# A change to a kernel

A Trainium2 kernel in raw Bass. Each change is traced through the code before it is run; then its result is given, and at the end why.

## The inputs

From the reference program:

~~~python
kernel_name = 'mk_adaln_ffn_d2_seqx_r8_5d6784'
~~~

The reference program's inputs, by name, type and shape:

~~~text
x: float32 [128, 32, 512]
cond_128: float32 [128, 128]
fside_S_0: float32 [32]
L0_cond_W0: float32 [128, 128]
L0_cond_b0: float32 [128]
L0_cond_W1: float32 [128, 128]
L0_cond_b1: float32 [128]
L0_cond_W2: float32 [128, 8]
L0_cond_b2: float32 [8]
L0_cond_weight: float32 [8, 32, 32, 1]
L0_cond_bias_k: float32 [8, 32]
L0_ffn_W_up: float32 [512, 512]
L0_ffn_gate_w: float32 [4, 512]
L0_ffn_expert_bias: float32 [4]
L0_ffn_lora_A: float32 [4, 8, 512]
L0_ffn_lora_B: float32 [4, 512, 8]
L1_cond_weight: float32 [32, 8, 9]
L1_cond_c_weight: float32 [32, 128]
L1_ffn_W_base: float32 [512, 512]
L1_ffn_b_base: float32 [512]
L1_ffn_W_gate: float32 [8, 512]
L1_ffn_A: float32 [8, 16, 512]
L1_ffn_B: float32 [8, 512, 16]
~~~

## The kernel

This version passes the check below. Parts that the changes do not touch are left out, as marked.

~~~python
from contextlib import ExitStack
import concourse.bass as bass
from concourse import mybir
ALU = mybir.AluOpType
ACT = mybir.ActivationFunctionType
AX_X = mybir.AxisListType.X
F32 = mybir.dt.float32
F32R = mybir.dt.float32r
U32 = mybir.dt.uint32
P = 128
B = 128
C = 32
H = 512
SPT = P // C
NT = B // SPT
NQ = 4
NM = H // NQ
KC = H // P
E0, R0 = 4, 8
Z0 = E0 * R0
E1, R1 = 8, 16
KATT = 8
TAPS = 9
GROUPS = 4
GC = C // GROUPS
NP = 8
NB = H // NP
PADB = NB + 1
GP = 2
CG = C // GP
WIN = 2 * NP
PADT = TAPS + 2 * (NP - 1)
HALF = H // 2
L0W = H + Z0 + E0
L1W = HALF + P + E1
XQ = 16 * SPT
EARLY = 4 * P
SOON = 5
REST = 3
LOWEST = -3.4028234663852886e38
def adaln_ffn(nc, x, cond, fside, W0, b0, W1, b1, W2, b2, wmix, bias_k, w_up, gate_w,
              ebias, lora_a, lora_b, wconv, wctx, w_base, b_base, w_gate, a1, bb1, out):
    x_rows = x.rearrange("b c h -> (b c) h")
    out_rows = out.rearrange("b c h -> (b c) h")
    rows_dram = nc.dram_tensor("agg_rows", [B * C], F32, kind="Internal").ap()
    mix_dram = nc.dram_tensor("agg_mix", [B, C * C], F32, kind="Internal").ap()
    with ExitStack() as ctx:
        def sb(name, shape, dt=F32):
            return ctx.enter_context(nc.sbuf_tensor(name, shape, dt))
        def sem(name):
            return ctx.enter_context(nc.semaphore(name))
        def bank(name, banks=1):
            return ctx.enter_context(nc.psum_tensor(name, [P, banks, 512], F32))
        ps_mix, ps_conv, ps_turn, ps_ct = (bank(n) for n in ("ps_mix", "ps_conv", "ps_turn", "ps_ct"))
        ps_up, ps_base = bank("ps_up", 2), bank("ps_base", 2)
# ... lines 56 to 85 left out
        b1_hi, b1_lo = sb("b1_hi", [P, H], F32R), sb("b1_lo", [P, H], F32R)
# ... lines 87 to 107 left out
        xq = sb("xq", [P, GP, SPT, PADB])
        xq_hi, xq_lo = sb("xq_hi", [P, GP, SPT, PADB], F32R), sb("xq_lo", [P, GP, SPT, PADB], F32R)
# ... lines 110 to 114 left out
        hT_hi, hT_lo = sb("hT_hi", [P, P], F32R), sb("hT_lo", [P, P], F32R)
        ot = sb("ot", [P, 2, H])
# ... lines 117 to 123 left out
        xq_in, stored = [sem("xq_in0"), sem("xq_in1")], [sem("stored0"), sem("stored1")]
# ... lines 125 to 137 left out
        wmix_copied, lane_copied, lb_copied, b1_copied = (sem("wmix_copied"), sem("lane_copied"),
                                                          sem("lb_copied"), sem("b1_copied"))
        fill_done, fill_hi, fill_lo = sem("fill_done"), sem("fill_hi"), sem("fill_lo")
        basep_ready, a1p_ready, g1p_ready = sem("basep_ready"), sem("a1p_ready"), sem("g1p_ready")
        prod_done, gsum_done, mixw_done = sem("prod_done"), sem("gsum_done"), sem("mixw_done")
        mix_done, y32_done, yhi_done, ylo_done = sem("mix_done"), sem("y32_done"), sem("yhi_done"), sem("ylo_done")
        up_done, gate0_step, z_ready, zt_done, zT_ready = (sem("up_done"), sem("gate0_step"), sem("z_ready"),
                                                           sem("zt_done"), sem("zT_ready"))
        upgate_done, basegate_done = sem("upgate_done"), sem("basegate_done")
        in_wk, mixb_done, mixb_ready, mixb_out, mix_in = (sem("in_wk"), sem("mixb_done"), sem("mixb_ready"),
                                                          sem("mixb_out"), sem("mix_in"))
        mix_zero, xtp_done = sem("mix_zero"), sem("xtp_done")
        lb_done, x1_done, x1b_done = sem("lb_done"), sem("x1_done"), sem("x1b_done")
        xqhi_done, xqlo_done, ct_done = sem("xqhi_done"), sem("xqlo_done"), sem("ct_done")
        conv_done, c32_done, chi_done, clo_done = sem("conv_done"), sem("c32_done"), sem("chi_done"), sem("clo_done")
        c32b_done = sem("c32b_done")
        base_done, gate1_step, m81_ready, e2_ready, hw_done = (sem("base_done"), sem("gate1_step"), sem("m81_ready"),
                                                               sem("e2_ready"), sem("hw_done"))
        zhi_done, slots_ready = sem("zhi_done"), sem("slots_ready")
        ht_done, hthi_done, htlo_done = sem("ht_done"), sem("hthi_done"), sem("htlo_done")
        delta_done, out_done = sem("delta_done"), sem("out_done")
        fills = []
        def up_columns(w, q):
            return w[:, :, 0:H].rearrange("p k (j q m) -> p q k j m", j=2, q=NQ)[:, q]
        for q in range(NQ):
            fills.append(((in_up[q * 2 // NQ], 32), [wup_raw[:, q, k * P:(k + 1) * P] for k in range(KC)], KC, NM,
                          up_columns(up_hi, q), up_columns(up_lo, q)))
        ga = [ga_raw[:, k * P:(k + 1) * P] for k in range(KC)]
        fills.append(((in_small0, 64), ga, KC, Z0 + E0, up_hi[:, :, H:L0W], up_lo[:, :, H:L0W]))
        LB_FILL = len(fills)
        fills.append(((lb_copied, 1), [lb_rep[:, q].rearrange("m a e r -> m (a e r)")
                                        for q in range(NQ)], NQ, NM, None, None))
        for k in range(KC):
            cols = slice(k * P, (k + 1) * P)
            fills.append(((basep_ready, KC), [base_p[:, dc, cols] for dc in range(KC)], KC, P,
                          base_hi[:, k, :, 0:HALF].rearrange("m j (k d) -> m j k d", k=2),
                          base_lo[:, k, :, 0:HALF].rearrange("m j (k d) -> m j k d", k=2)))
        fills.append(((a1p_ready, 1), [a1_p[:, k * P:(k + 1) * P] for k in range(KC)], KC, P,
                      base_hi[:, :, 0, HALF:HALF + P], base_lo[:, :, 0, HALF:HALF + P]))
        fills.append(((b1_copied, 1), [b1m_t[:, q].rearrange("m e r -> m (e r)") for q in range(NQ)], NQ, NM,
                      b1_hi[:].rearrange("p (m q) -> p q m", q=NQ), b1_lo[:].rearrange("p (m q) -> p q m", q=NQ)))
        fills.append(((g1p_ready, 1), [g1_p[:, k * P:(k + 1) * P] for k in range(KC)], KC, E1,
                      base_hi[:, :, 0, HALF + P:L1W], base_lo[:, :, 0, HALF + P:L1W]))
        NF = len(fills)
        NF1 = LB_FILL + 1
        NF2 = NF1 + KC
        bank_of = [ps_up[:, 0], ps_up[:, 1], ps_base[:, 0], ps_base[:, 1], ps_ct[:, 0], ps_turn[:, 0],
                   ps_base[:, 0], ps_base[:, 1], ps_ct[:, 0], ps_conv[:, 0],
                   ps_base[:, 0], ps_base[:, 1], ps_ct[:, 0]]
        bank_free = [None, None, None, None, (wmix_ready, 1), None,
                     (fill_lo, 3), (fill_lo, 4), (fill_lo, 5), (ctx_ready, 1),
                     (fill_lo, 7), (fill_lo, 8), (fill_lo, 9)]
        assert len(bank_of) == len(bank_free) == NF
        def fill_bank(n, parts=P):
            _, _, cnt, width, hi, _ = fills[n]
            v = bank_of[n][0:parts, 0:cnt * width].rearrange("p (k d) -> p k d", k=cnt)
            if n == LB_FILL or n < NQ:
                v = v.rearrange("p k (j m) -> p k j m", j=2)
            elif len(hi.shape) == 4:
                v = v.rearrange("p (j k) d -> p j k d", j=2)
            return v
        def lora_columns(w):
            return w.rearrange("p (j q m) -> p q j m", j=2, q=NQ)
        def once(tile):
            return not isinstance(tile, int) or 0 <= tile < NT
        def soon(tile):
            return isinstance(tile, int) and tile < SOON
        def after(eng, sem, count):
            if not isinstance(count, int) or count > 0:
                eng.wait_ge(sem, count)
        FIRST, LAST = 4, NT - 2
        STEPS = NT + 2
        def iterate(eng, body):
            for i in range(FIRST):
                body(i, i % 2)
            with eng.Fori(FIRST // 2, LAST // 2) as pair:
                body(pair * 2, 0)
                body(pair * 2 + 1, 1)
            for i in range(LAST, STEPS):
                body(i, i % 2)
        def pair_count(i, par, off):
            return (i + (off - (par + off) % 2)) * 8 + 16
        def chunk_major(c, gp):
            return c[:].rearrange("m k (b g o) -> m g b k o", b=SPT, g=GP)[:, gp]
        def turned(gp):
            return ps_ct[:, 0, gp * HALF:(gp + 1) * HALF].rearrange("m (b k o) -> m b k o", b=SPT, k=KC)
        def conv_columns(w):
            return w[:].rearrange("k g b (p o) -> k (b p) g o", p=NP)
        def conv_turns():
            return ps_mix[:, 0].rearrange("k (s g o) -> k s g o", s=WIN, g=GP)
        def columns_of(x):
            return x.rearrange("p (m j r) -> p j r m", j=2, r=NQ)
        def shifted(j):
            return x1s[:, NQ:NP, 0:NB] if j == 0 else x1s[:, 0:NQ, 1:PADB]
        ps_of = (ps_conv, ps_mix)
        def mix_columns(half):
            return mix_b[:, :, half * C // 2:(half + 1) * C // 2].rearrange("b i o -> b o i")
        def move_x(eng, gp, b):
            eng.dma_start(xq[:, gp, b], x1s[b * C + gp * CG:b * C + (gp + 1) * CG]).then_inc(xq_in[gp], 16)
        block = ctx.enter_context(nc.Block())
        @block.sync
        def _(sp):
            def load_x(t, par):
                sp.dma_start(xt[:, par], x_rows[bass.ds(t * P, P), :]).then_inc(x_in[par], 16)
            def load_base(half):
                k2 = slice(half * KC // 2, (half + 1) * KC // 2)
                sp.dma_start(wbase_raw[:, k2], w_base.rearrange("(k p) h -> p k h", p=P)[:, k2])\
                    .then_inc(in_base[half], 16)
# ... lines 246 to 276 left out
            def body(i, par):
                if once(i):
                    if not isinstance(i, int) or i + 2 < NT:
                        if isinstance(i, int) and i == 0:
                            sp.wait_ge(xtp_done, 1)
                        sp.wait_ge(ylo_done, i + 1)
                        load_x(i + 2, par)
                    sp.wait_ge(x1_done, 2 * (i + 1))
                    for gp in range(GP):
                        for b in range(SPT // 2 + gp):
                            move_x(sp, gp, b)
                if isinstance(i, int) and i < REST:
                    part = (B * C - EARLY) // REST
                    cols = slice(EARLY + i * part, B * C if i == REST - 1 else EARLY + (i + 1) * part)
                    sp.dma_start(rows[:, cols], rows_dram[cols].partition_broadcast(P)).then_inc(rows_in[1], 16)
                if isinstance(i, int) and i == 1:
                    sp.wait_ge(mixb_ready, 2)
                    sp.dma_start(mix_dram, mix_b[:].rearrange("b i o -> b (i o)")).then_inc(mixb_out, 16)
                if isinstance(i, int) and i in (2, 3):
                    if i == 2:
                        sp.wait_ge(mixb_out, 16)
                        sp.wait_ge(mix_zero, 1)
                    for s in range((i - 2) * SPT // 2, (i - 1) * SPT // 2):
                        rows_s = slice(s * C, (s + 1) * C)
                        sp.dma_start(mix_all[rows_s, :, rows_s],
                                     mix_dram.rearrange("(t s) (i o) -> s i t o", s=SPT, o=C)[s]).then_inc(mix_in, 16)
                if once(i - 2):
                    sp.wait_ge(out_done, (i - 1) * 2)
                    sp.dma_start(out_rows[bass.ds((i - 2) * P, P), :], ot[:, par]).then_inc(stored[par], 16)
            iterate(sp, body)
            for par in range(2):
                sp.wait_ge(stored[par], 16 * (NT // 2))
        @block.gpsimd
        def _(pool):
            pool.memset(ident[:], 0.0).then_inc(ident_zero, 1)
            pool.wait_ge(ident_zero, 1)
            pool.affine_select(out=ident[:], in_=ident[:], compare_op=ALU.not_equal, fill=1.0, base=0,
                               pattern=[[-1, P]], channel_multiplier=1).then_inc(ident_ready, 1)
            pool.dma_start(ga_raw[0:Z0], lora_a.rearrange("e r h -> (e r) h")).then_inc(in_small0, 16)
            pool.dma_start(ga_raw[Z0:Z0 + E0], gate_w).then_inc(in_small0, 16)
            for j in range(2):
                pool.dma_start(lb_raw[j * NB:(j + 1) * NB].rearrange("m e q r -> m e (q r)"),
                               lora_b.rearrange("e (m j q) r -> j m e (q r)", j=2, q=NQ)[j]).then_inc(in_small0, 16)
            pool.dma_start(wconv_s[:], wconv.rearrange("o i k -> o (i k)")).then_inc(in_conv, 16)
            pool.iota(iota8[:], [[1, E1]], base=0, channel_multiplier=0,
                      allow_small_or_imprecise_dtypes=True).then_inc(consts_ready, 1)
            pool.iota(iota_e[:], [[1, E0], [0, R0]], base=0, channel_multiplier=0,
                      allow_small_or_imprecise_dtypes=True).then_inc(consts_ready, 1)
            pool.memset(x1s[:], 0.0).then_inc(consts_ready, 1)
            pool.memset(mix_all[:], 0.0).then_inc(mix_zero, 1)
            def make_prod(t):
                after(pool, gsum_done, t * 2)
                pool.tensor_tensor(prod[:], wmix_t[:], att_b[:, bass.ds(t, 1), :].to_broadcast([P, C, KATT]),
                                   ALU.mult).then_inc(prod_done, 1)
            def order_x(t, par):
                pool.tensor_copy(xtp[:, par].rearrange("p (j r m) -> p j r m", j=2, r=NQ), columns_of(xt[:, par]))\
                    .then_inc(xtp_done, 1)
# ... lines 334 to 343 left out
            def order_rows(to, w, done):
                for half in range(2):
                    cols = slice(half * HALF, (half + 1) * HALF)
                    cp = pool.tensor_copy(to[:, cols].rearrange("d (a k m) -> d a k m", a=2, k=NQ),
                                          w[:, cols].rearrange("d (m k a) -> d a k m", a=2, k=NQ))
                cp.then_inc(done, 1)
            pool.wait_ge(in_base[0], 16)
            for dc in range(KC // 2):
                order_rows(base_p[:, dc], wbase_raw[:, dc], basep_ready)
            pool.wait_ge(y32_done, 1)
            pool.wait_ge(yhi_done, 1)
            pool.tensor_tensor(y_lo[:], y32[:], y_hi[:], ALU.subtract).then_inc(ylo_done, 1)
            pool.wait_ge(in_base[1], 16)
            for dc in range(KC // 2, KC):
                order_rows(base_p[:, dc], wbase_raw[:, dc], basep_ready)
            make_prod(2)
            pool.wait_ge(x_in[0], 16)
            order_x(0, 0)
            pool.wait_ge(in_a1, 16)
            order_rows(a1_p, a1_raw, a1p_ready)
            pool.wait_ge(in_gate, 16)
            order_rows(g1_p, g1_raw, g1p_ready)
            pool.wait_ge(in_b1, 16)
            pool.tensor_copy(b1m_t[:], b1m_raw[:].rearrange("m e q r -> m q e r")).then_inc(b1_copied, 1)
            def body(i, par):
                if once(i - 1):
                    for gp in range(GP):
                        pool.wait_ge(xqhi_done, 2 * i - 1 + gp)
                        pool.wait_ge(xq_in[gp], i * XQ)
                        pool.tensor_tensor(xq_lo[:, gp], xq[:, gp], xq_hi[:, gp], ALU.subtract)\
                            .then_inc(xqlo_done, 1)
                    if isinstance(i, int) and i == 1:
                        pool.wait_ge(in_rows, 32)
                    if once(i + 1):
                        pool.wait_ge(x_in[1 - par], (i + par) * 8 + 16)
                    pool.wait_ge(x1_done, 2 * i)
                    after(pool, out_done, (i - 2) * 2)
                    for j in range(2):
                        pool.tensor_tensor(columns_of(x1b[:, 1 - par])[:, j], shifted(j), columns_of(bbase_s[:])[:, j],
                                           ALU.add).then_inc(x1b_done, 1)
                if isinstance(i, int) and i + 3 < SOON:
                    make_prod(i + 3)
                if once(i + 1):
                    if not once(i - 1):
                        pool.wait_ge(x_in[1 - par], 16)
                    order_x(i + 1, 1 - par)
                if once(i + 1):
                    pool.wait_ge(y32_done, i + 2)
                    pool.wait_ge(yhi_done, i + 2)
                    pool.tensor_tensor(y_lo[:], y32[:], y_hi[:], ALU.subtract).then_inc(ylo_done, 1)
            iterate(pool, body)
        @block.scalar
        def _(act):
# ... lines 397 to 410 left out
            def high_part(n):
                act.wait_ge(fill_done, n + 1)
                if n == LB_FILL:
                    v = fill_bank(n, 3 * Z0)
                    act.activation(lora_columns(lb_w[0:2 * Z0]), v[0:2 * Z0], ACT.Copy).then_inc(fill_hi, 1)
                    act.activation(lora_columns(lb_tmp[2 * Z0:]), v[2 * Z0:], ACT.Copy).then_inc(fill_hi, 1)
                else:
                    act.activation(fills[n][4], fill_bank(n), ACT.Copy).then_inc(fill_hi, 1)
            def x_high(i, gp):
                act.wait_ge(xq_in[gp], i * XQ)
                after(act, conv_done, 2 * i - 3 + gp)
                act.activation(xq_hi[:, gp], xq[:, gp], ACT.Copy).then_inc(xqhi_done, 1)
            def z_high(t):
                act.wait_ge(zt_done, t + 1)
                act.activation(zT[:], ps_turn[0:3 * Z0, 0, 0:P], ACT.Copy).then_inc(zhi_done, 1)
            def conv_out(t):
                act.wait_ge(conv_done, 2 * t + 1)
                after(act, ct_done, 2 * t - 1)
                for b in range(SPT):
                    cols = slice(b * NB, (b + 1) * NB)
                    act.activation(c32[:, 0, cols], ps_of[0][:, 0, cols], ACT.Identity,
                                   bias=biasT[:, 0, bass.ds(t * SPT + b, 1)]).then_inc(c32_done, 1)
            def y_high(t):
                act.wait_ge(y32_done, t + 1)
                act.activation(y_hi[:], y32[:], ACT.Copy).then_inc(yhi_done, 1)
# ... lines 436 to 450 left out
            def body(i, par):
                if once(i - 1):
                    x_high(i, 0)
                if once(i - 2):
                    act.wait_ge(m81_ready, i - 1)
                    act.activation(e2[:], m81[:, 0:1], ACT.Exp, bias=m81[:, 1:2], scale=-1.0).then_inc(e2_ready, 1)
                if once(i - 1):
                    x_high(i, 1)
                if once(i - 2):
                    act.wait_ge(ht_done, i - 1)
                    act.activation(hT_hi[:], ps_turn[:, 0, 0:P], ACT.Copy).then_inc(hthi_done, 1)
                if isinstance(i, int) and i == 0:
                    high_part(NF1)
                    high_part(NF1 + 1)
                if once(i - 1):
                    conv_out(i - 1)
                if once(i):
                    z_high(i)
                if isinstance(i, int) and i == 0:
                    for n in range(NF1 + 2, NF2):
                        high_part(n)
                    y_high(1)
                if once(i - 1):
                    act.wait_ge(ct_done, i * 2)
                    for gp in range(GP):
                        act.activation(chunk_major(c_hi, gp), turned(gp), ACT.Copy).then_inc(chi_done, 1)
                if once(i):
                    act.wait_ge(x1_done, 2 * (i + 1))
                    for gp in range(GP):
                        for b in range(SPT // 2 + gp, SPT):
                            move_x(act, gp, b)
                if once(i + 1) and once(i - 1):
                    y_high(i + 1)
                if isinstance(i, int) and i == 0:
                    for n in range(NF2, NF):
                        high_part(n)
                    act.wait_ge(mixb_done, 1)
                    act.activation(mix_columns(0), ps_conv[:, 0].rearrange("b (o i) -> b o i", i=C), ACT.Copy)\
                        .then_inc(mixb_ready, 1)
            iterate(act, body)
        @block.vector
        def _(dve):
            dve.wait_ge(ident_ready, 1)
            dve.tensor_reduce(quad[:], ident[:].rearrange("p (j r) -> p j r", j=SPT), AX_X, ALU.add)\
                .then_inc(masks_ready, 1)
            dve.tensor_reduce(lane4[:], ident[:].rearrange("p (t j) -> p j t", j=SPT), AX_X, ALU.add)\
                .then_inc(masks_ready, 1)
            dve.tensor_reduce(tile_of[:], ident[:].rearrange("p (t j) -> p t j", j=SPT), AX_X, ALU.add)\
                .then_inc(masks_ready, 1)
            dve.tensor_reduce(group_of[:], ident[0:C, 0:C].rearrange("p (g r) -> p g r", g=GROUPS), AX_X, ALU.add)\
                .then_inc(masks_ready, 1)
            dve.wait_ge(masks_ready, 4)
            dve.tensor_tensor(parity_of[:], group_of[:, 0:GP], group_of[:, GP:GROUPS], ALU.add).then_inc(masks_ready, 1)
            dve.memset(gl0[:], LOWEST).then_inc(masks_ready, 1)
            dve.memset(taps[:], 0.0).then_inc(taps_zero, 1)
            def low_part(n):
                dve.wait_ge(fill_hi, n + 1 + (n >= LB_FILL))
                if n == LB_FILL:
                    dve.tensor_tensor(lora_columns(lb_w[2 * Z0:]), fill_bank(n, 3 * Z0)[2 * Z0:],
                                      lora_columns(lb_tmp[2 * Z0:]), ALU.subtract).then_inc(fill_lo, 1)
                else:
                    dve.tensor_tensor(fills[n][5], fill_bank(n), fills[n][4], ALU.subtract).then_inc(fill_lo, 1)
            def mix_sums(t, half):
                if half == 0:
                    dve.wait_ge(prod_done, t + 1)
                    after(dve, mixw_done, t * 2)
                o2 = slice(half * C // 2, (half + 1) * C // 2)
                dve.tensor_reduce(gsum[:, o2], prod[:, o2], AX_X, ALU.add).then_inc(gsum_done, 1)
            def mix_blocks(t, half):
                if half == 0:
                    dve.wait_ge(gsum_done, t * 2 + 2)
                    after(dve, mix_done, t)
                b2 = slice(half * SPT // 2, (half + 1) * SPT // 2)
                dve.tensor_tensor(mix_w[:, b2], gsum[:].unsqueeze(1).to_broadcast([P, SPT // 2, C]),
                                  quad[:, b2].unsqueeze(2).to_broadcast([P, SPT // 2, C]), ALU.mult)\
                    .then_inc(mixw_done, 1)
            def y_sum(t):
                if isinstance(t, int) and t == EARLY // P:
                    dve.wait_ge(rows_in[1], 16 * REST)
                dve.wait_ge(mix_done, t + 1)
                after(dve, ylo_done, t)
                dve.tensor_tensor(y32[:], ps_mix[:, 0].rearrange("p (k r) -> p k r", k=KC),
                                  rows[:, bass.ds(t * P, P)].unsqueeze(1).to_broadcast([P, KC, P]),
                                  ALU.add).then_inc(y32_done, 1)
# ... lines 535 to 546 left out
            dve.wait_ge(att_step, 2)
            dve.tensor_scalar(negm[:], mx[:], -1.0, None, ALU.mult).then_inc(att_step, 1)
            dve.wait_ge(exp_done, 1)
            dve.reciprocal(exrec[:], exsum[:]).then_inc(att_step, 1)
            dve.wait_ge(att_step, 4)
            dve.tensor_scalar(att[:], ex[:], exrec[:, 0:1], None, ALU.mult).then_inc(att_step, 1)
            dve.wait_ge(att_step, 5)
            dve.wait_ge(masks_ready, 6)
# ... lines 555 to 578 left out
            dve.tensor_copy(wctxT[:], ps_conv[:, 0, 0:C].rearrange("p (g o) -> p g o", g=GP).unsqueeze(2)
                            .to_broadcast([P, GP, NP, CG])).then_inc(wctx_copied, 1)
            low_part(2)
            dve.wait_ge(rows_in[0], 16)
# ... lines 583 to 587 left out
            dve.tensor_tensor(biasT[:], ps_conv[:, 0, 0:GP * B].rearrange("p (g b) -> p g b", g=GP),
                              fside_s[:].unsqueeze(2).to_broadcast([P, GP, B]), ALU.add).then_inc(ctx_ready, 1)
            dve.wait_ge(convhi_ready, 1)
            dve.tensor_tensor(conv_columns(conv_lo), conv_turns(), conv_columns(conv_hi), ALU.subtract)\
# ... lines 592 to 595 left out
            def turned_low(t):
                dve.wait_ge(hthi_done, t + 1)
                dve.tensor_tensor(hT_lo[:], ps_turn[:, 0, 0:P], hT_hi[:], ALU.subtract).then_inc(htlo_done, 1)
            def x1_sum(t, par):
                if isinstance(t, int) and t == 0:
                    dve.wait_ge(consts_ready, 3)
                after(dve, xq_in[0], t * XQ)
                after(dve, xq_in[1], t * XQ)
                after(dve, x1b_done, 2 * t)
                dve.wait_ge(xtp_done, t + 1)
                for j in range(2):
                    dve.wait_ge(lb_done, 2 * t + j + 1)
                    dve.tensor_tensor(shifted(j), ps_up[:, j, 0:HALF].rearrange("p (r m) -> p r m", r=NQ),
                                      xtp[:, par, j * HALF:(j + 1) * HALF].rearrange("p (r m) -> p r m", r=NQ),
                                      ALU.add).then_inc(x1_done, 1)
            def z_low(t):
                dve.wait_ge(zhi_done, t + 1)
                dve.tensor_tensor(zT[Z0:2 * Z0], ps_turn[Z0:2 * Z0, 0, 0:P], zT[Z0:2 * Z0], ALU.subtract)\
                    .then_inc(zT_ready, 1)
            def conv_sum(t):
                dve.wait_ge(conv_done, 2 * t + 2)
                after(dve, ct_done, 2 * t)
                dve.tensor_tensor(c32[:, 1].rearrange("p (b m) -> p b m", b=SPT),
                                  ps_of[1][:, 0, 0:HALF].rearrange("p (b m) -> p b m", b=SPT),
                                  biasT[:, 1, bass.ds(t * SPT, SPT)].unsqueeze(2).to_broadcast([P, SPT, NB]),
                                  ALU.add).then_inc(c32b_done, 1)
            def turn_c(t, gp):
                if gp == 0:
                    after(dve, clo_done, 2 * t)
                if gp == 0:
                    dve.wait_ge(c32_done, (t + 1) * SPT)
                else:
                    dve.wait_ge(c32b_done, t + 1)
                dve.transpose(ps_ct[:, 0, gp * HALF:(gp + 1) * HALF], c32[:, gp]).then_inc(ct_done, 1)
            def out_sum(i, par, j):
                if j == 0:
                    dve.wait_ge(delta_done, i - 1)
                    dve.wait_ge(x1b_done, 2 * (i - 1))
                    after(dve, stored[par], pair_count(i, par, -4))
                dve.tensor_tensor(ot[:, par, j * HALF:(j + 1) * HALF], ps_base[:, j, 0:HALF],
                                  x1b[:, par, j * HALF:(j + 1) * HALF], ALU.add).then_inc(out_done, 1)
            G1 = 5
            G0 = 3
            slots = ps_base[:, 0, L1W:L1W + E1]
            def body(i, par):
                if once(i - 2):
                    t = i - 2
                    logits = ps_base[:, 0, HALF + P:L1W]
                    dve.wait_ge(basegate_done, t + 1)
                    if soon(i + 1):
                        mix_blocks(i + 1, 0)
                    else:
                        dve.memset(beat[:], 0.0)
                    dve.max(m81[:], logits).then_inc(m81_ready, 1)
                    dve.wait_ge(m81_ready, t + 1)
                    if soon(i + 1):
                        mix_blocks(i + 1, 1)
                    else:
                        dve.memset(beat[:], 0.0)
                    dve.max_index(ix1[:], m81[:], logits).then_inc(gate1_step, 1)
                    dve.wait_ge(e2_ready, t + 1)
                    dve.tensor_scalar(den[:], e2[:], 1.0, None, ALU.add).then_inc(gate1_step, 1)
                    dve.wait_ge(gate1_step, t * G1 + 1)
                    dve.scalar_tensor_tensor(r1[:], slots, ix1[:, 1:2], e2[:].to_broadcast([P, E1]),
# ... lines 660 to 667 left out
                    dve.scalar_tensor_tensor(
                        hw[:], ps_base[:, 0, HALF:HALF + P].rearrange("p (e r) -> p e r", r=R1),
                        erec[:, 0:1], route[:].unsqueeze(2).to_broadcast([P, E1, R1]),
                        ALU.mult, ALU.mult).then_inc(hw_done, 1)
# ... lines 672 to 674 left out
                if once(i):
                    dve.wait_ge(upgate_done, i + 1)
                    dve.tensor_tensor(gl0[:, 0:E0], ps_up[:, 1, HALF + Z0:HALF + Z0 + E0], ebias_s[:], ALU.add)\
                        .then_inc(gate0_step, 1)
                    dve.wait_ge(gate0_step, i * G0 + 1)
                    if soon(i + 2):
                        mix_sums(i + 2, 0)
                    else:
                        dve.memset(beat[:], 0.0)
                    dve.max(m80[:], gl0[:]).then_inc(gate0_step, 1)
                    dve.wait_ge(gate0_step, i * G0 + 2)
                    if soon(i + 2):
                        mix_sums(i + 2, 1)
                    else:
                        dve.memset(beat[:], 0.0)
                    dve.max_index(ix0[:], m80[:], gl0[:]).then_inc(gate0_step, 1)
                    dve.wait_ge(gate0_step, i * G0 + 3)
                    after(dve, zt_done, i)
                    dve.scalar_tensor_tensor(zm[:], iota_e[:].rearrange("p e r -> p (e r)").unsqueeze(1)
                                             .to_broadcast([P, 3, Z0]), ix0[:, 0:1],
                                             ps_up[:, 1, HALF:HALF + Z0].unsqueeze(1).to_broadcast([P, 3, Z0]),
                                             ALU.is_equal, ALU.mult).then_inc(z_ready, 1)
                if once(i - 2):
                    turned_low(i - 2)
                if isinstance(i, int) and i == 0:
                    low_part(NF1)
                if once(i - 1):
                    conv_sum(i - 1)
                    turn_c(i - 1, 0)
                if once(i):
                    z_low(i)
                if once(i - 1):
                    turn_c(i - 1, 1)
                if isinstance(i, int) and i == 0:
                    low_part(NF1 + 1)
                if once(i):
                    x1_sum(i, par)
                if once(i - 2):
                    out_sum(i, par, 0)
                if once(i - 1):
                    dve.wait_ge(chi_done, i * 2)
                    for gp in range(GP):
                        dve.tensor_tensor(chunk_major(c_lo, gp), turned(gp), chunk_major(c_hi, gp), ALU.subtract)\
                            .then_inc(clo_done, 1)
                if once(i - 2):
                    out_sum(i, par, 1)
                if once(i + 1):
                    y_sum(i + 1)
                if isinstance(i, int) and i == 0:
                    for n in range(NF1 + 2, NF):
                        low_part(n)
# ... lines 726 to 729 left out
                    dve.wait_ge(fill_lo, NF)
                    dve.tensor_copy(slots, iota8[:]).then_inc(slots_ready, 1)
            iterate(dve, body)
        @block.tensor
        def _(pe):
            pe.wait_ge(ident_ready, 1)
            def fill(n):
                load, blocks, cnt, width, _, _ = fills[n]
                pe.wait_ge(*load)
                if bank_free[n]:
                    pe.wait_ge(*bank_free[n])
                for k, src in enumerate(blocks):
                    rows_in_, cols = src.shape[0], width
                    outp = 3 * Z0 if n == LB_FILL else P
                    mm = pe.transpose(bank_of[n][0:outp, k * cols:(k + 1) * cols], src,
                                      ident[0:rows_in_, 0:rows_in_])
                mm.then_inc(fill_done, 1)
            pe.wait_ge(in_cond, 16)
            pe.transpose(ps_mix[:, 0, 0:P], cond_s[:], ident[:]).then_inc(cond_turned, 1)
            pe.wait_ge(in_mlp[0], 32)
            pe.wait_ge(cond_copied, 1)
            pe.matmul(ps_mix[:, 0, 0:P], W0_s[:], condT[:], start=True, stop=True).then_inc(mlp_done, 1)
            pe.wait_ge(in_mlp[1], 32)
            pe.wait_ge(gelu_done, 1)
            pe.matmul(ps_mix[:, 0, 0:P], W1_s[:], h1T[:], start=True, stop=True).then_inc(mlp_done, 1)
            pe.wait_ge(in_mlp[2], 32)
            pe.wait_ge(gelu_done, 2)
            pe.matmul(ps_mix[:, 0, 0:KATT], h2T[:], W2_s[:], start=True, stop=True).then_inc(mlp_done, 1)
            pe.wait_ge(wmix_copied, 1)
            for k in range(KATT):
                mm = pe.transpose(ps_ct[:, 0, k * C:(k + 1) * C],
                                  wmix_rep[:, k].rearrange("o b i -> o (b i)"), ident[0:C, 0:C])
            mm.then_inc(wmix_turned, 1)
            pe.wait_ge(att_step, 5)
            pe.transpose(ps_mix[0:KATT, 0, 0:P], att[:], ident[:]).then_inc(att_turned, 1)
            pe.wait_ge(in_bias, 16)
            pe.wait_ge(attT_copied, 1)
            pe.matmul(ps_mix[:, 0, 0:C], attT[:], biask_s[:], start=True, stop=True).then_inc(aggb_done, 1)
            pe.wait_ge(spread_ready, 1)
            pe.wait_ge(lane_copied, 1)
            pe.matmul(ps_conv[:, 0, 0:NT * KATT], lane_rep[:].rearrange("p j o -> p (j o)"),
                      att_spread[:].rearrange("p t k -> p (t k)"), start=True, stop=True)\
                .then_inc(attb_done, 1)
            def up_half(t, j, cols, done, turn=None):
                into = ps_up[:, j, 0:cols.stop - cols.start]
                for k in range(KC):
                    if k == 1 and turn is not None:
                        turn(t)
                    for w in (up_hi, up_lo):
                        pe.matmul(into, y_hi[:, k], w[:, k, cols], start=(k == 0 and w is up_hi),
                                  stop=False, skip_group_check=True)
                if j == 1:
                    pe.wait_ge(ylo_done, t + 1)
                for k in range(KC):
                    mm = pe.matmul(into, y_lo[:, k], up_hi[:, k, cols], start=False,
                                   stop=(k == KC - 1), skip_group_check=True)
                mm.then_inc(done, 1)
            def conv(t, gp, turn=None):
                pe.wait_ge(xqhi_done, 2 * t + gp + 1)
                if gp == 0:
                    after(pe, c32_done, t * SPT)
                else:
                    after(pe, c32b_done, t)
                for n, (rhs, w) in enumerate(((xq_hi, conv_hi), (xq_hi, conv_lo), (xq_lo, conv_hi))):
                    if n == 2:
                        if turn is not None:
                            turn(t - 1)
                        pe.wait_ge(xqlo_done, 2 * t + gp + 1)
                    for part in range(2):
                        mm = pe.matmul(ps_of[gp][:, 0, 0:HALF], w[:, gp, part], rhs[:, gp, :, part:part + NB],
                                       start=(n == 0 and part == 0), stop=(n == 2 and part == 1),
                                       skip_group_check=True)
                mm.then_inc(conv_done, 1)
            def turn_hw(t):
                pe.wait_ge(hw_done, t + 1)
                pe.wait_ge(zT_ready, t + 2 if once(t + 1) else NT)
                pe.transpose(ps_turn[:, 0, 0:P], hw[:].rearrange("p e r -> p (e r)"), ident[:])\
                    .then_inc(ht_done, 1)
            def turn_z(t):
                pe.wait_ge(z_ready, t + 1)
                after(pe, htlo_done, t - 1)
                after(pe, zT_ready, t)
                pe.transpose(ps_turn[0:3 * Z0, 0, 0:P],
                             zm[:].rearrange("p a z -> p (a z)"),
                             ident[:]).then_inc(zt_done, 1)
            def lora_delta(t):
                pe.wait_ge(zT_ready, t + 1)
                for j in range(2):
                    pe.matmul(ps_up[:, j, 0:HALF], zT[:], lb_w[:, j * HALF:(j + 1) * HALF],
                              start=False, stop=True, skip_group_check=True).then_inc(lb_done, 1)
            def mix(t, par):
                pe.wait_ge(x_in[par], pair_of_x(t, par))
                if isinstance(t, int) and t < SOON:
                    pe.wait_ge(mixw_done, (t + 1) * 2)
                    weights = mix_w[:].rearrange("p b o -> p (b o)")
                else:
                    weights = mix_all[:, bass.ds(t, 1), :].rearrange("p t o -> p (t o)")
                if isinstance(t, int) and t == 1:
                    pe.wait_ge(conv_ready, 1)
                if once(t - 2):
                    pe.wait_ge(c32b_done, t - 1)
                for k in range(KC):
                    mm = pe.matmul(ps_mix[:, 0, k * P:(k + 1) * P], xt[:, par, k * P:(k + 1) * P], weights,
                                   start=True, stop=True)
                mm.then_inc(mix_done, 1)
            def pair_of_x(t, par):
                return (t - par) * 8 + 16
# ... lines 837 to 845 left out
            for gp in range(GP):
                mm = pe.matmul(ps_conv[:, 0, gp * B:(gp + 1) * B], wctxT[:, gp].rearrange("c p o -> c (p o)"), condT[:],
                               start=True, stop=True)
            mm.then_inc(ctx_done, 1)
            for n in range(3, NF1):
                fill(n)
            pe.wait_ge(taps_ready, 1 + GP)
            pe.wait_ge(y32_done, 1)
            for part in range(2):
                for p in range(NP):
                    s = part * NP + p
                    mm = pe.transpose(ps_mix[:, 0, s * C:(s + 1) * C],
                                      taps_q[:, part * NP + NP - 1 - p].rearrange("o g i q -> o (g i q)"),
                                      ident[0:C, 0:C])
            mm.then_inc(conv_turned, 1)
            pe.wait_ge(fill_lo, LB_FILL)
            def body(i, par):
                last = isinstance(i, int) and i >= NT
                if once(i):
                    pe.wait_ge(yhi_done, i + 1)
                    after(pe, x1_done, i)
                    up_half(i, 1, slice(HALF, L0W), upgate_done)
                if isinstance(i, int) and i < 2:
                    up_half(i, 0, slice(0, HALF), up_done)
                if isinstance(i, int) and i == 0:
                    for n in range(NF1, NF2 - 1):
                        fill(n)
                    pe.wait_ge(fill_lo, NF1)
                if isinstance(i, int) and i == 1:
                    pe.wait_ge(consts_ready, 3)
                    pe.wait_ge(fill_lo, NF)
                    pe.wait_ge(mixb_ready, 2)
                    pe.wait_ge(slots_ready, 1)
                if once(i - 1):
                    if last and once(i - 2):
                        turn_hw(i - 2)
                    conv(i - 1, 0, turn_hw if once(i - 2) and not last else None)
                    conv(i - 1, 1)
                elif last:
                    turn_hw(i - 2)
                if once(i):
                    if isinstance(i, int) and i < 2:
                        turn_z(i)
                    else:
                        up_half(i, 0, slice(0, HALF), up_done, turn_z)
                    if isinstance(i, int) and i == 0:
                        fill(NF2 - 1)
                    lora_delta(i)
                if once(i - 2):
                    pe.wait_ge(hthi_done, i - 1)
                    for n, (lhs, w) in enumerate(((hT_hi, b1_hi), (hT_hi, b1_lo), (hT_lo, b1_hi))):
                        if n == 2:
                            pe.wait_ge(htlo_done, i - 1)
                        for j in range(2):
                            mm = pe.matmul(ps_base[:, j, 0:HALF], lhs[:], w[:, j * HALF:(j + 1) * HALF],
                                           start=False, stop=(n == 2), skip_group_check=True)
                    mm.then_inc(delta_done, 1)
                if once(i + 1):
                    mix(i + 1, 1 - par)
                if isinstance(i, int) and i == 0:
                    for n in range(NF2, NF):
                        fill(n)
                    pe.wait_ge(in_wk, 16)
                    pe.wait_ge(fill_lo, NF2)
                    for half, to in enumerate((ps_conv, ps_turn)):
                        pe.matmul(to[:, 0], attT[:], wk_s[:, half * H:(half + 1) * H], start=True, stop=True)\
                            .then_inc(mixb_done, 1)
                if once(i - 1):
                    for j, width, done in ((0, L1W, basegate_done), (1, HALF, base_done)):
                        after(pe, out_done, (i - 2) * 2 + 1 + j)
                        for q in range(NQ):
                            if j == 0 and q == 0:
                                pe.wait_ge(chi_done, 2 * i)
                            for w in (base_hi, base_lo):
                                pe.matmul(ps_base[:, j, 0:width], c_hi[:, q], w[:, q, j, 0:width],
                                          start=(q == 0 and w is base_hi), stop=False, skip_group_check=True)
                        if j == 0:
                            pe.wait_ge(clo_done, 2 * i)
                        for q in range(NQ):
                            mm = pe.matmul(ps_base[:, j, 0:width], c_lo[:, q], base_hi[:, q, j, 0:width],
                                           start=False, stop=(q == NQ - 1), skip_group_check=True)
                        mm.then_inc(done, 1)
                if isinstance(i, int) and i == FIRST - 1:
                    pe.wait_ge(mix_in, 16 * SPT)
            iterate(pe, body)
_INS = ['x', 'cond_128', 'fside_S_0', 'L0_cond_W0', 'L0_cond_b0', 'L0_cond_W1', 'L0_cond_b1', 'L0_cond_W2',
# ... lines 932 to 934 left out
def kernel(**inputs):
# ... lines 936 to 941 left out
    for name in _INS:
        a = _np.ascontiguousarray(inputs[name])
        arrays[f"in_{name}"] = a
        args.append(nc.dram_tensor(f"in_{name}", a.shape, _mybir.dt.from_np(a.dtype), kind="ExternalInput").ap())
    out = nc.dram_tensor("out_x", (B, C, H), F32, kind="ExternalOutput")
# ... lines 947 to 949 left out
~~~

## The check

Each version is built for the chip and then run in the instruction-level simulator with its race detector on. The run must end, and the outputs must be finite and agree with the reference within bounds. A version can fail by a data race, a semaphore race, a deadlock, NaN or inf, wrong values, a read of memory that it has not written, or a refusal by the build. The simulator fills memory that was never written with NaN and refuses most reads of bytes that still belong to an earlier tile.

## Change 1, to the kernel above

~~~diff
--- before.py
+++ after.py
@@ -153,7 +153,7 @@
         c32b_done = sem("c32b_done")
         base_done, gate1_step, m81_ready, e2_ready, hw_done = (sem("base_done"), sem("gate1_step"), sem("m81_ready"),
                                                                sem("e2_ready"), sem("hw_done"))
-        zhi_done, slots_ready = sem("zhi_done"), sem("slots_ready")
+        zhi_done, slots_ready, xqlo_last = sem("zhi_done"), sem("slots_ready"), sem("xqlo_last")
         ht_done, hthi_done, htlo_done = sem("ht_done"), sem("hthi_done"), sem("htlo_done")
         delta_done, out_done = sem("delta_done"), sem("out_done")
         fills = []
@@ -301,11 +301,15 @@
                         sp.dma_start(mix_all[rows_s, :, rows_s],
                                      mix_dram.rearrange("(t s) (i o) -> s i t o", s=SPT, o=C)[s]).then_inc(mix_in, 16)
                 if once(i - 2):
-                    sp.wait_ge(out_done, (i - 1) * 2)
-                    sp.dma_start(out_rows[bass.ds((i - 2) * P, P), :], ot[:, par]).then_inc(stored[par], 16)
+                    if isinstance(i, int) and i - 2 == NT - 1:
+                        sp.wait_ge(out_done, NT * 2 - 1)
+                        sp.dma_start(out_rows[(NT - 1) * P:NT * P, 0:HALF], ot[:, par, 0:HALF]).then_inc(stored[par], 16)
+                    else:
+                        sp.wait_ge(out_done, (i - 1) * 2)
+                        sp.dma_start(out_rows[bass.ds((i - 2) * P, P), :], ot[:, par]).then_inc(stored[par], 16)
             iterate(sp, body)
             for par in range(2):
-                sp.wait_ge(stored[par], 16 * (NT // 2))
+                sp.wait_ge(stored[par], 16 * (NT // 2) + 16 * par)
         @block.gpsimd
         def _(pool):
             pool.memset(ident[:], 0.0).then_inc(ident_zero, 1)
@@ -367,7 +371,7 @@
             pool.tensor_copy(b1m_t[:], b1m_raw[:].rearrange("m e q r -> m q e r")).then_inc(b1_copied, 1)
             def body(i, par):
                 if once(i - 1):
-                    for gp in range(GP):
+                    for gp in range(1 if isinstance(i, int) and i == NT else GP):
                         pool.wait_ge(xqhi_done, 2 * i - 1 + gp)
                         pool.wait_ge(xq_in[gp], i * XQ)
                         pool.tensor_tensor(xq_lo[:, gp], xq[:, gp], xq_hi[:, gp], ALU.subtract)\
@@ -488,6 +492,9 @@
                     act.activation(mix_columns(0), ps_conv[:, 0].rearrange("b (o i) -> b o i", i=C), ACT.Copy)\
                         .then_inc(mixb_ready, 1)
             iterate(act, body)
+            act.wait_ge(out_done, NT * 2)
+            act.dma_start(out_rows[(NT - 1) * P:NT * P, HALF:H], ot[:, (NT - 1) % 2, HALF:H])\
+                .then_inc(stored[(NT - 1) % 2], 16)
         @block.vector
         def _(dve):
             dve.wait_ge(ident_ready, 1)
@@ -628,6 +635,8 @@
                     dve.wait_ge(c32b_done, t + 1)
                 dve.transpose(ps_ct[:, 0, gp * HALF:(gp + 1) * HALF], c32[:, gp]).then_inc(ct_done, 1)
             def out_sum(i, par, j):
+                if isinstance(i, int) and i - 2 == NT - 1:
+                    dve.wait_ge(delta_done, NT + j)
                 if j == 0:
                     dve.wait_ge(delta_done, i - 1)
                     dve.wait_ge(x1b_done, 2 * (i - 1))
@@ -694,6 +703,10 @@
                                              .to_broadcast([P, 3, Z0]), ix0[:, 0:1],
                                              ps_up[:, 1, HALF:HALF + Z0].unsqueeze(1).to_broadcast([P, 3, Z0]),
                                              ALU.is_equal, ALU.mult).then_inc(z_ready, 1)
+                if isinstance(i, int) and i == NT:
+                    dve.wait_ge(xqhi_done, 2 * NT)
+                    dve.wait_ge(xq_in[1], NT * XQ)
+                    dve.tensor_tensor(xq_lo[:, 1], xq[:, 1], xq_hi[:, 1], ALU.subtract).then_inc(xqlo_last, 1)
                 if once(i - 2):
                     turned_low(i - 2)
                 if isinstance(i, int) and i == 0:
@@ -794,7 +807,10 @@
                     if n == 2:
                         if turn is not None:
                             turn(t - 1)
-                        pe.wait_ge(xqlo_done, 2 * t + gp + 1)
+                        if gp == 1 and isinstance(t, int) and t == NT - 1:
+                            pe.wait_ge(xqlo_last, 1)
+                        else:
+                            pe.wait_ge(xqlo_done, 2 * t + gp + 1)
                     for part in range(2):
                         mm = pe.matmul(ps_of[gp][:, 0, 0:HALF], w[:, gp, part], rhs[:, gp, :, part:part + NB],
                                        start=(n == 0 and part == 0), stop=(n == 2 and part == 1),
@@ -877,9 +893,9 @@
                     pe.wait_ge(mixb_ready, 2)
                     pe.wait_ge(slots_ready, 1)
                 if once(i - 1):
-                    if last and once(i - 2):
+                    conv(i - 1, 0, turn_hw if once(i - 2) and not last else None)
+                    if last:
                         turn_hw(i - 2)
-                    conv(i - 1, 0, turn_hw if once(i - 2) and not last else None)
                     conv(i - 1, 1)
                 elif last:
                     turn_hw(i - 2)
@@ -893,6 +909,15 @@
                     lora_delta(i)
                 if once(i - 2):
                     pe.wait_ge(hthi_done, i - 1)
+                    if isinstance(i, int) and i - 2 == NT - 1:
+                        for j in range(2):
+                            for n, (lhs, w) in enumerate(((hT_hi, b1_hi), (hT_hi, b1_lo), (hT_lo, b1_hi))):
+                                if n == 2 and j == 0:
+                                    pe.wait_ge(htlo_done, i - 1)
+                                mm = pe.matmul(ps_base[:, j, 0:HALF], lhs[:], w[:, j * HALF:(j + 1) * HALF],
+                                               start=False, stop=(n == 2), skip_group_check=True)
+                            mm.then_inc(delta_done, 1)
+                        return
                     for n, (lhs, w) in enumerate(((hT_hi, b1_hi), (hT_hi, b1_lo), (hT_lo, b1_hi))):
                         if n == 2:
                             pe.wait_ge(htlo_done, i - 1)
~~~

### Trace

1. The hunks, in order.
- A new semaphore `xqlo_last`.
- SP: the store of tile NT-1 covers only columns 0:HALF and waits for `out_done` 2*NT-1. The closing wait on `stored[1]` rises by 16.
- Pool: at i == NT only gp 0 of `xq_lo` is made.
- ACT: after its loop it waits for `out_done` 2*NT and stores columns HALF:H of the last tile.
- DVE `out_sum`: an extra wait on `delta_done` NT+j at the last tile.
- DVE body: at i == NT it computes `xq_lo[:, 1]` and increments `xqlo_last`.
- PE `conv`: gp 1 of tile NT-1 waits for `xqlo_last`.
- PE body: at i = 32 `turn_hw` moves between the two convs.
- PE delta: for tile NT-1 the matmuls run j-outer, with two increments of `delta_done`, then `return`.

2. Constants: SPT = 4, NT = 32, STEPS = 34. Steps 0-3 and 30-33 are Python integers; 4-29 run in the `Fori`. Each new condition tests `isinstance(i, int)` (or t) first, so loop expressions never reach the comparisons. The special steps 32 and 33 are static.

3. Stores and `stored[1]`. Step 33 has par 1 and stores tile 31 from `ot[:, 1]`; `(NT - 1) % 2` is also 1. Odd tiles 1..29 give 15 increments, 240. Tile 31 now gives two, so 272 = 16*16 + 16. `stored[0]` stays at 256. Could DVE's reuse wait be met by the wrong increments? `pair_count(33, 1, -4)`: (1-4)%2 = 1, so (33-5)*8+16 = 240, exactly the 15 earlier DMAs. Both new DMAs wait for `out_done` 63 or 64, which DVE raises only after that wait. The Trainium skill's DMA page warns that two DMAs in flight on one semaphore make intermediate counts meaningless; here the only later wait is 272, which needs every increment of both.

4. `out_done` counts: two per tile, tiles 0..30 give 62. The 63rd comes from `out_sum(33, 1, 0)`, which writes `ot[:, 1, 0:HALF]`, the half SP stores. The 64th covers HALF:H, the half ACT stores. The DRAM column ranges are disjoint and together make the full row. ACT already issues DMAs in `move_x`, so the queue is legal.

5. Pool at i = 32. It waits for `xqhi_done` 63 and `xq_in[0]` 32*64 = 2048 and raises `xqlo_done` to 63. `conv(31, 0)` asks 2*31+0+1 = 63, met. `conv(31, 1)` would have asked 64, and it now asks `xqlo_last`. No printed wait asks for `xqlo_done` 64. The waits removed from Pool are `xqhi_done` 64 and `xq_in[1]` 2048; do the remaining Pool instructions need them? They add `shifted(j)` of `x1s` into `x1b`, guarded by `x1_done` 64 and `out_done` 60. They touch neither `xq` nor `xq_lo`, so nothing depended on the removed pair.

6. DVE's new subtraction. It reads `xq[:, 1]`: per tile, gp 1 gets 3 DMAs from SP (b 0..2) and 1 from ACT (b 3), 64 counts, so 2048 means all of tile 31. It reads `xq_hi[:, 1]` after `xqhi_done` 64, which is `x_high(32, 1)`. It writes `xq_lo[:, 1]`: is `conv(30, 1)` finished reading? `x_high(32, 1)` waits for `conv_done` 2*32-3+1 = 62, the final matmul of `conv(30, 1)`. That conv had itself waited for Pool's write with `xqlo_done` 62, so Pool's old write is ordered too. Operands are SBUF, partition start 0, F32R output from a DVE subtract just as `hT_lo` has it. No later `move_x` rewrites `xq`.

7. Deadlock at i = 32, by engine.
- ACT: `x_high(32, 0)`, wait `m81_ready` 31, e2, `x_high(32, 1)`, wait `ht_done` 31, `hT_hi`, then `conv_out(31)` waiting for `conv_done` 63.
- DVE: gate work for tile 30, which raises `m81_ready` and consumes `e2_ready`, then `hw`; next the new block waiting for `xqhi_done` 64; then `turned_low(30)` waiting for `hthi_done` 31.
- PE: `conv(31, 0)`, `turn_hw(30)`, `conv(31, 1)`.
ACT reaches `x_high(32, 1)` with m81 from DVE and `conv_done` 62 from PE step 31, so DVE's new wait ends. `conv(31, 0)` needs only ACT, Pool and `c32_done` 124 (`conv_out(30)`, step 31). `turn_hw(30)` needs `hw_done` 31 and `zT_ready` 32, both earlier in DVE's program than the new block or in step 31. `conv(31, 1)` needs `c32b_done` 31 from step 31 and `xqlo_last`, which DVE raises before its wait on `hthi_done`. There is no cycle. Lines 660-667 and 672-674 of the DVE gate are left out; they precede the new block.

8. The moved transpose. It writes `ps_turn`. Earlier readers there are `z_high(31)` and `z_low(31)`, covered by `zT_ready` 32, and ACT's `hT_hi` of tile 29 and `turned_low(29)`, covered by PE's waits for `hthi_done` 30 and `htlo_done` 30 in step 31. `conv(31, 0)` writes `ps_conv`, and the waits inside `conv` travel with it. `conv(31, 1)` writes `ps_mix` after `c32b_done` 31, and the `y_sum(31)` reader finished before `yhi_done` 32 in step 31. While DVE or ACT reads `ps_turn`, PE is in another bank. At i = 33 `once(32)` is false, and `elif last` runs `turn_hw(31)` with `hw_done` 32 and `zT_ready` 32. PE had waited for `htlo_done` 31 in step 32, so the overwrite of `ps_turn` is ordered.

9. The last delta. Tiles 0..30 leave `delta_done` at 31; the j = 0 chain gives 32, j = 1 gives 33. `out_sum(33, 1, 0)` asks 32 (twice), j = 1 asks 33. Does DVE's read of half 0 collide with PE still writing half 1? `ps_base` has two banks, `[:, 0]` and `[:, 1]`, each 512 fp32 = 2 KiB, so the banks differ, which is what the PSUM page requires. Within each j the three products are the same and start is False onto the same base. The `htlo_done` 32 wait at n == 2, j == 0 precedes every `hT_lo` use, j = 1 included. DVE raises it in `turned_low(31)`, before `out_sum`.

10. The `return` at step 33 skips `mix(34)`, the i == 0 block, the base block needing `once(32)`, and the FIRST-1 line: all false there.

11. Remaining printed wait for `x1b_done` 64 at `out_sum` is still met, since Pool's x1b work at i = 32 is untouched. One more semaphore is a small growth, though some declarations are left out.

12. Weighing: no fault was met. The riskiest new access is DVE's write of `xq_lo[:, 1]` in place of Pool's; `dve.wait_ge(xqhi_done, 2 * NT)` closes it through `conv_done` 62. The forecast is a pass.

Verdict before the run: it passes the check (chance of passing: 92 in 100).

### Result

The version passed the check. It also gave the right result on a Trainium2 chip.

## Why change 1 passed

A near version failed with a semaphore race:

~~~text
SemaphoreRace: DVE (I-1434) increments semaphore 191:xqlo_done from 63 to 64 and is not ordered after PE (I-2391)'s wait for it >= 63, which can be met by Pool (I-424) (incremented it to 63) and also by this update: on hardware the wait may pass after either.
~~~

From that version to this one:

~~~diff
--- before.py
+++ after.py
@@ -154,5 +154,5 @@
         base_done, gate1_step, m81_ready, e2_ready, hw_done = (sem("base_done"), sem("gate1_step"), sem("m81_ready"),
                                                                sem("e2_ready"), sem("hw_done"))
-        zhi_done, slots_ready = sem("zhi_done"), sem("slots_ready")
+        zhi_done, slots_ready, xqlo_last = sem("zhi_done"), sem("slots_ready"), sem("xqlo_last")
         ht_done, hthi_done, htlo_done = sem("ht_done"), sem("hthi_done"), sem("htlo_done")
         delta_done, out_done = sem("delta_done"), sem("out_done")
@@ -707,5 +707,5 @@
                     dve.wait_ge(xqhi_done, 2 * NT)
                     dve.wait_ge(xq_in[1], NT * XQ)
-                    dve.tensor_tensor(xq_lo[:, 1], xq[:, 1], xq_hi[:, 1], ALU.subtract).then_inc(xqlo_done, 1)
+                    dve.tensor_tensor(xq_lo[:, 1], xq[:, 1], xq_hi[:, 1], ALU.subtract).then_inc(xqlo_last, 1)
                 if once(i - 2):
                     turned_low(i - 2)
@@ -808,5 +808,8 @@
                         if turn is not None:
                             turn(t - 1)
-                        pe.wait_ge(xqlo_done, 2 * t + gp + 1)
+                        if gp == 1 and isinstance(t, int) and t == NT - 1:
+                            pe.wait_ge(xqlo_last, 1)
+                        else:
+                            pe.wait_ge(xqlo_done, 2 * t + gp + 1)
                     for part in range(2):
                         mm = pe.matmul(ps_of[gp][:, 0, 0:HALF], w[:, gp, part], rhs[:, gp, :, part:part + NB],
@@ -908,7 +911,8 @@
                     pe.wait_ge(hthi_done, i - 1)
                     if isinstance(i, int) and i - 2 == NT - 1:
-                        pe.wait_ge(htlo_done, i - 1)
                         for j in range(2):
                             for n, (lhs, w) in enumerate(((hT_hi, b1_hi), (hT_hi, b1_lo), (hT_lo, b1_hi))):
+                                if n == 2 and j == 0:
+                                    pe.wait_ge(htlo_done, i - 1)
                                 mm = pe.matmul(ps_base[:, j, 0:HALF], lhs[:], w[:, j * HALF:(j + 1) * HALF],
                                                start=False, stop=(n == 2), skip_group_check=True)
~~~

The easiest place to break is the count that `conv(31, 0)` waits on. PE waits for `xqlo_done` 63, meaning Pool has written `xq_lo[:, 0]` of tile 31, yet DVE now makes `xq_lo[:, 1]`. DVE's two waits, `xqhi_done` 64 and `xq_in[1]` 2048, say nothing of Pool's subtraction or of PE's wait.

In the near version DVE's subtraction ended in `.then_inc(xqlo_done, 1)`. The message names that update, from 63 to 64, as not ordered after PE's wait for 63, which Pool's update or DVE's can meet. With 62 standing, DVE's update landing first would let PE read `xq_lo[:, 0]` before Pool had finished it (not run).

Here DVE ends in `.then_inc(xqlo_last, 1)`, and `conv(31, 1)` takes `pe.wait_ge(xqlo_last, 1)`. `xqlo_done` stays with one producer, Pool, ending at 63, and `xqlo_last` has one increment and one wait. In the kernel before the change Pool made both halves in program order, so 63 could only mean half 0.

The deciding rule, behind the message: an increment that can meet a wait but is not counted by it must be ordered after the wait or after the increments that the wait counts. The moved write itself is held behind its old reader by `x_high(32, 1)`, which waits for `conv_done` 62.

The trace in hindsight. The forecast was right. Step 5 decided it: Pool alone brings `xqlo_done` to 63, `conv(31, 0)` asks for 63, and `conv(31, 1)` asks `xqlo_last`. The trace did not say why a second semaphore is needed: it never asked what DVE's update would do to the wait for 63 on a shared counter, and step 12 named the reuse of `xq_lo[:, 1]` as the riskiest point instead. The pass in the simulator and the right result on the chip are consistent with steps 7 and 9, on the order of waits at step 32 and the split `delta_done`. Step 7 met left-out DVE gate lines and step 11 left-out declarations; neither carried the verdict.

To carry over. When one part of a counted job moves to another engine, check whether the new engine's increment can meet an earlier wait meant for the old producer; if nothing orders it after that wait or after the increments that the wait counts, give it such an order or its own semaphore.
